# A change to a kernel

A Trainium2 kernel in raw Bass. Each change is traced through the code before it is run; then its result is given, and at the end why.

## The inputs

From the reference program:

~~~python
kernel_name = 'mk_prb_d1_jaxref_r4_dbcecd'
_drawn_inputs = setup_inputs
def setup_inputs(seed: int=0):
    np.random.seed(seed)
    _w = jnp.asarray
    def _L0_attn_setup():
        import jax, jax.numpy as jnp
        import numpy as np
        B, L, D_IN, D_OUT, H, WIN = (1, 512, 256, 256, 16, 64)
        D_H = D_OUT // H
        key = jax.random.key(seed)
        ks = jax.random.split(key, 5)
        s = 0.02
        return {'x': jax.random.normal(ks[0], (B, L, D_IN), dtype=jnp.float32), 'Wq': jax.random.normal(ks[1], (D_IN, D_OUT), dtype=jnp.float32) * s, 'Wk': jax.random.normal(ks[2], (D_IN, D_OUT), dtype=jnp.float32) * s, 'Wv': jax.random.normal(ks[3], (D_IN, D_OUT), dtype=jnp.float32) * s, 'Wo': jax.random.normal(ks[4], (D_OUT, D_IN), dtype=jnp.float32) * s}
    _L0_attn_in = _L0_attn_setup()
    def _L0_ffn_setup():
        import jax, jax.numpy as jnp
        import numpy as np
        EPS = 1e-06
        LN_EPS = 1e-05
        def _absmean_core(W):
            gamma = jnp.mean(jnp.abs(W)) + EPS
            Ws = W / gamma
            Wq = jnp.sign(Ws) * jnp.minimum(jnp.round(jnp.abs(Ws)), 1.0)
            return (Wq, gamma)
        @jax.custom_vjp
        def absmean(W):
            return _absmean_core(W)[0]
        def _absmean_fwd(W):
            Wq, gamma = _absmean_core(W)
            return (Wq, gamma)
        def _absmean_bwd(gamma, g):
            return (g / gamma,)
        absmean.defvjp(_absmean_fwd, _absmean_bwd)
        def layernorm(x, w, b, eps=LN_EPS):
            mu = jnp.mean(x, axis=-1, keepdims=True)
            var = jnp.mean((x - mu) ** 2, axis=-1, keepdims=True)
            return (x - mu) * jax.lax.rsqrt(var + eps) * w + b
        key = jax.random.key(seed)
        k1, k2, k3 = jax.random.split(key, 3)
        d, h = (256, 1024)
        B, T = (8, 512)
        return {'x': jax.random.normal(k1, (B, T, d), jnp.float32), 'W_fc': jax.random.normal(k2, (h, d), jnp.float32), 'ln_w': jnp.ones((h,), jnp.float32), 'ln_b': jnp.zeros((h,), jnp.float32), 'W_proj': jax.random.normal(k3, (d, h), jnp.float32)}
    _L0_ffn_in = _L0_ffn_setup()
    _d = {'L0_attn_x': _L0_attn_in['x'], 'L0_attn_Wq': _L0_attn_in['Wq'], 'L0_attn_Wk': _L0_attn_in['Wk'], 'L0_attn_Wv': _L0_attn_in['Wv'], 'L0_attn_Wo': _L0_attn_in['Wo'], 'L0_ffn_W_fc': _L0_ffn_in['W_fc'], 'L0_ffn_ln_w': _L0_ffn_in['ln_w'], 'L0_ffn_ln_b': _L0_ffn_in['ln_b'], 'L0_ffn_W_proj': _L0_ffn_in['W_proj']}
    _x0 = _d['L0_attn_x']
    _d['L0_attn_x'] = jax.random.normal(jax.random.fold_in(jax.random.key(seed), 1), (8, 512, 256), dtype=_x0.dtype)
    del _x0
    return _d
def setup_inputs(seed=0):
    import zlib
    import numpy as np
    out = dict(_drawn_inputs(seed))
    spreads = {'L0_ffn_ln_w': (1.0, 0.2), 'L0_ffn_ln_b': (0.0, 0.1)}
    factors = {'L0_attn_Wq': 8.0, 'L0_attn_Wk': 8.0, 'L0_attn_Wv': 8.0, 'L0_attn_Wo': 8.0}
    for name, (base, spread) in spreads.items():
        noise = np.random.default_rng([zlib.crc32(name.encode()), seed]).standard_normal(out[name].shape)
        drawn = base * np.exp(spread * noise) if base else spread * noise
        out[name] = jnp.asarray(drawn.astype(out[name].dtype))
    for name, factor in factors.items():
        out[name] = (out[name] * factor).astype(out[name].dtype)
    return out
~~~

## The kernel

This version passes the check below. Parts that the changes do not touch are left out, as marked.

~~~python
import concourse.bass as bass
from concourse import mybir
from contextlib import ExitStack
def attention_and_ternary_ffn(
    nc: bass.Bass,
    x: bass.AP,
    w_q: bass.AP,
    w_k: bass.AP,
    w_v: bass.AP,
    w_o: bass.AP,
    w_fc: bass.AP,
    ln_w: bass.AP,
    ln_b: bass.AP,
    w_proj: bass.AP,
    out: bass.AP,
):
    fp32 = mybir.dt.float32
    fp16 = mybir.dt.float16
    bf16 = mybir.dt.bfloat16
    u32 = mybir.dt.uint32
    ALU = mybir.AluOpType
    ACT = mybir.ActivationFunctionType
    AX = mybir.AxisListType
    P = 128
    NB, L, D = x.shape
    HID = w_fc.shape[1]
    H = 16
    DH = D // H
    W = 64
    NT = L // P
    KD = D // P
    NH = HID // P
    NF = NH // 2
    NJ = L // W
    NP = H // 2
    HALF = NJ // 2
    VC = 2 * DH + 1
    LN_EPS = 1e-5
    EPS = 1e-6
    NEG = -1e38
    SMALLEST = 2.0 ** -100
    ctx = ExitStack()
    with ctx:
        def sb(name, shape, dt):
            return ctx.enter_context(nc.sbuf_tensor(name, shape, dt))
        def sem(name):
            return ctx.enter_context(nc.semaphore(name))
# ... lines 48 to 61 left out
        ntheta = sb("ntheta", [P, 2], fp32)
        exp_scale = sb("exp_scale", [P, 1], fp32)
        attn_scale = sb("attn_scale", [P, 1], fp32)
        crow = sb("crow", [1, 2 * D], fp32)
        csum = sb("csum", [P, 2, D], fp32)
        ident = sb("ident", [P, P], fp32)
        ones = sb("ones", [P, P], fp32)
        expo = sb("expo", [P, NT], fp32)
        onehot = sb("onehot", [P, P], bf16)
        mask_q = sb("mask_q", [P, 2, 4, P], bf16)
        mask_k = sb("mask_k", [P, 2, P], bf16)
        bn6 = sb("bn6", [P, NT, 6], fp32)
        mv = sb("mv", [P, NT, 2], fp32)
        veps = sb("veps", [P, NT], fp32)
        rstd = sb("rstd", [P, NT], fp32)
        xn = sb("xn", [P, NT, D], fp32)
        res = sb("res", [P, NT, D], fp32)
        xt_hi = sb("xt_hi", [P, KD, L], fp16)
        xt_lo = sb("xt_lo", [P, KD, L], fp16)
        qk_split = sb("qk_split", [P, 2, KD, 2, L], fp16)
        q_stack = sb("q_stack", [P, NP, NJ, P], fp16)
        k_stack = sb("k_stack", [P, NP, W + L], fp16)
        v_even = sb("v_even", [P, 2, NT, NP, VC], fp16)
        v_odd = sb("v_odd", [P, 2, NT, NP, VC], fp16)
        gel = sb("gel", [P, NF, 2, L], fp32)
        gsq = sb("gsq", [P, NF, 2, L], fp32)
        fc_raw = gel[:, 0:NF // 2].rearrange("p i a n -> p (i a n)").rearrange("p (k n) -> p k n", k=KD)
        gsum = sb("gsum", [P, 2, 2, L], fp32)
        gsum2 = sb("gsum2", [P, 2, L], fp32)
        g_hi = sb("g_hi", [P, NH, L], fp16)
        g_lo = sb("g_lo", [P, NH, L], fp16)
        negmax = sb("negmax", [P, NJ, NP], fp32)
        mt = sb("mt", [4 * NP, 2, 3, P], bf16)
        mt_left = sb("mt_left", [4 * NP, 2, 2, P], fp32)
        shift = sb("shift", [P, NJ, NP * P], bf16)
        PB = 3
        probs = sb("probs", [P, PB, NP, P], fp32)
        p_parts = sb("p_parts", [P, 2, PB, NP, P], fp16)
        p_hi, p_lo = p_parts[:, 0], p_parts[:, 1]
        flat = p_parts[:].rearrange("p a s u n -> p (a s u n)")
        proj_t32 = flat[:, 0:2 * NH * D].bitcast(fp32).rearrange("p (k n) -> p k n", k=NH)
        below = flat[:, 2 * NH * D:3 * NH * D]
        w_raw = probs[:].rearrange("p s u n -> p (s u n)")[:, 0:4 * KD * D].rearrange("p (a k n) -> p a k n", a=4, k=KD)
        rden = sb("rden", [P, NJ, NP], fp32)
        ctxn = sb("ctxn", [P, NJ, NP, DH], fp32)
        ct_hi = sb("ct_hi", [P, 2, L], fp16)
        ct_lo = sb("ct_lo", [P, 2, L], fp16)
# ... lines 109 to 117 left out
        scratch = nc.dram_tensor("qk_scratch", [2, 2, D, L], fp16, kind="Internal").ap()
        big = [ctx.enter_context(nc.psum_tensor(f"big{i}", [P, 2, 512], fp32)) for i in range(3)]
        small = [ctx.enter_context(nc.psum_tensor(f"small{i}", [P, 512], fp32)) for i in range(2)]
        PER = {}
        def event(name, per, unit=1, ahead=0):
            PER[name] = (sem(name), per * unit, unit, per * unit if ahead else 0)
            return name
        x_loaded = event("x_loaded", 1, 16)
        scratch_written = [event(f"scratch_written{s}", 2, 16) for s in range(2)]
        stacks_loaded = event("stacks_loaded", 16, 16)
        v_shifted = event("v_shifted", 4, 16)
        shift_loaded = [event(f"shift_loaded{h}", 3, 16) for h in range(2)]
        stored = event("stored", NT, 16, ahead=1)
        xt_done = event("xt_done", 1)
        qk_done = event("qk_done", 2)
        v_done = event("v_done", 1)
        fc_done = event("fc_done", NF)
        sa_done = event("sa_done", NJ)
        mt_done = event("mt_done", 2)
        mom_done = event("mom_done", 1)
        proj_done = event("proj_done", NT)
        st_done = event("st_done", NJ)
        pv_done = event("pv_done", NJ)
        ct_done = event("ct_done", 2)
# ... lines 142 to 147 left out
        exp_ready = event("exp_ready", NJ)
        p_hi_ready = event("p_hi_ready", NJ, ahead=1)
# ... lines 150 to 174 left out
        SUMS = 2 * (NF - 1)
        sum_ready = event("sum_ready", SUMS)
        ON_POOL = (5,)
# ... lines 178 to 182 left out
        pool_const = sem("pool_const")
        consts_ready = sem("consts_ready")
        dve_pre = sem("dve_pre")
        red_ready = sem("red_ready")
        red_done = sem("red_done")
        crow_done = sem("crow_done")
        crow_ready = sem("crow_ready")
        csum_done = sem("csum_done")
        onehot_ready = sem("onehot_ready")
        tiles_zeroed = sem("tiles_zeroed")
        shift_filled = sem("shift_filled")
        scales_ready = sem("scales_ready")
        w_hi_ready = sem("w_hi_ready")
        w_ready = sem("w_ready")
        ternary_ready = sem("ternary_ready")
        proj_t_ready = sem("proj_t_ready")
        csum_ready = sem("csum_ready")
        def count(b, name, n):
            _, per, unit, start = PER[name]
            return b * per + (n * unit + start)
        def wait(eng, b, name, n):
            eng.wait_ge(PER[name][0], count(b, name, n))
        def sig(name):
            return PER[name][0], PER[name][2]
        def start_ahead(eng, *names):
            for name in names:
                eng.sem_inc(PER[name][0], PER[name][3])
        FRONT = [("xt", 0), ("qk", 0), ("qk", 1), ("v", 0), ("fc", 0), ("fc", 1), ("fc", 2), ("fc", 3)]
        BOTH = [("sa", 0), ("sa", 1), ("sa", 2), ("sa", 3), ("sa", 4), ("mom", 0), ("mt", 0), ("sa", 5), ("sa", 6), ("sa", 7),
# ... lines 212 to 215 left out
        BACK = [j for j in BOTH if j not in FRONT]
        READ_OUT = {"xt": xt_ready, "qk": qk_ready, "v": v_ready, "fc": gelu_ready, "sa": max_ready,
                    "mt": mt_ready, "mom": moments_ready, "proj": proj_added, "st": p_hi_ready,
                    "pv": ctx_ready, "ct": ct_ready, "wo": y_ready}
        IN_BIG = ("xt", "qk", "v", "fc", "sa", "st")
        slot = {}
# ... lines 222 to 224 left out
        def wait_slot(eng, b, order, i):
            mine = slot[order[i]]
            ahead = [j for j in order[:i] if slot[j] is mine]
            if ahead:
                kind, n = ahead[-1]
                wait(eng, b + 1 if (kind, n) in FRONT and order is not FRONT else b, READ_OUT[kind], n + 1)
            elif order is not FRONT:
                backs = [j for j in BOTH if slot[j] is mine and j not in FRONT]
                fronts = [j for j in BOTH if slot[j] is mine and j in FRONT]
                kind, n = backs[-1]
                assert PER[READ_OUT[kind]][3]
                wait(eng, b, READ_OUT[kind], n + 1 - PER[READ_OUT[kind]][1])
                for kind, n in fronts:
                    wait(eng, b, READ_OUT[kind], n + 1)
        block = ctx.enter_context(nc.Block())
        @block.sync
        def _(sp):
            def load_x(b):
                sp.dma_start(x_in[:], x[b].rearrange("(t p) d -> p t d", p=P)).then_inc(*sig(x_loaded))
            def write_scratch(b, s):
                for part, ready in enumerate((qk_hi_ready, qk_ready)):
                    wait(sp, b, ready, s + 1)
                    sp.dma_start(scratch[s, part].rearrange("(k p) n -> p k n", p=P),
                                 qk_split[:, s, :, part]).then_inc(*sig(scratch_written[s]))
            def load_stack(b, s):
                wait(sp, b, scratch_written[s], 2)
                for half in range(2):
                    for a in range(2):
                        for c in range(2):
                            r = half * 4 * DH + (a * 2 + c) * DH
                            src = scratch[s, a if s == 0 else c].rearrange("(u d i) n -> u d i n", u=2, d=DH)[half]
                            if s == 0:
                                src = src.rearrange("d i (j q) -> d (i j) q", q=W)
                                dst = q_stack[r:r + DH].rearrange("p i j (u q) -> p (i j) u q", u=2)[:, :, half]
                            else:
                                dst = k_stack[r:r + DH, :, W:]
                            sp.dma_start(dst, src).then_inc(*sig(stacks_loaded))
            def shift_values(b):
                for part, ready in enumerate((v_hi_ready, v_ready)):
                    wait(sp, b, ready, 1)
                    sp.dma_start(v_odd[0:W, part, 1:NT], v_even[W:P, part, 0:NT - 1]).then_inc(*sig(v_shifted))
                    sp.dma_start(v_odd[W:P, part], v_even[0:W, part]).then_inc(*sig(v_shifted))
            def load_shift(b, h):
                wait(sp, b, mt_ready, h + 1)
                for c in range(3):
                    sp.dma_start(shift[W + c:W + c + 1, h * HALF:(h + 1) * HALF, :], mt[:, h, c, :]).then_inc(
                        *sig(shift_loaded[h]))
            def store(b, t):
                wait(sp, b, y_ready, t + 1)
                sp.dma_start(out[b, t * P:(t + 1) * P, :], y_out[:, t]).then_inc(*sig(stored))
            load_x(0)
            for i, w in enumerate((w_q, w_k, w_v, w_o)):
                sp.dma_start(w_raw[:, i], w.rearrange("(k p) n -> p k n", p=P)).then_inc(w_loaded, 16)
            sp.dma_start(lnw[:], ln_w).then_inc(ln_loaded, 16)
            sp.dma_start(lnb[:], ln_b).then_inc(ln_loaded, 16)
            sp.dma_start(fc_raw, w_fc.rearrange("(k p) n -> p k n", p=P)).then_inc(fc_loaded, 16)
            sp.dma_start(proj_raw, w_proj.rearrange("(k p) n -> p k n", p=P)).then_inc(fc_loaded, 16)
            start_ahead(sp, stored)
            for s in range(2):
                write_scratch(0, s)
            sp.wait_ge(tiles_zeroed, 1)
            for s in range(2):
                load_stack(0, s)
            shift_values(0)
            wait(sp, 0, res_ready, 1)
            wait(sp, 0, xn_ready, 1)
            load_x(1)
            sp.wait_ge(shift_filled, 1)
            with sp.Fori(0, NB - 1) as b:
                nxt = (b + 2) % NB
                for v in [nxt * (L * D) * 4, b * (L * D) * 4, count(b, st_done, NJ)] + [
                        count(b, mt_ready, h + 1) for h in range(2)] + [
                        count(b, y_ready, t + 1) for t in range(NT)] + [
                        count(b + 1, name, n) for name, n in (
                            (qk_hi_ready, 1), (qk_hi_ready, 2), (qk_ready, 1), (qk_ready, 2), (res_ready, 1),
                            (scratch_written[0], 2), (v_hi_ready, 1), (v_ready, 1), (xn_ready, 1))]:
                    sp.compute_val(v)
                load_shift(b, 0)
                load_shift(b, 1)
                write_scratch(b + 1, 0)
                write_scratch(b + 1, 1)
                wait(sp, b, st_done, NJ)
                load_stack(b + 1, 0)
                load_stack(b + 1, 1)
                wait(sp, b + 1, xn_ready, 1)
                wait(sp, b + 1, res_ready, 1)
                load_x(nxt)
                shift_values(b + 1)
# ... lines 313 to 319 left out
            for t in range(NT):
                store(last, t)
            wait(sp, last, stored, NT)
        @block.gpsimd
        def _(pool):
            g = nc.gpsimd
            steps = [0]
            def step(ins):
                steps[0] += 1
                ins.then_inc(pool_const, 1)
                pool.wait_ge(pool_const, steps[0])
            def token_rstd(b):
                wait(pool, b, veps_ready, 1)
                g.tensor_tensor(rstd[:], veps[:], expo[:], ALU.pow).then_inc(*sig(rstd_ready))
            def hidden_rstd(b):
                wait(pool, b, var_ready, 1)
                g.tensor_tensor(rstd2[:], var2[:], expo[:], ALU.pow).then_inc(*sig(rstd2_ready))
            def residual(b):
                wait(pool, b, x_loaded, 1)
                wait(pool, b, proj_added, 0)
                g.tensor_tensor(res[:], x_in[:], csum[:, 1:2, :].broadcast_to([P, NT, D]), ALU.add).then_inc(
                    *sig(res_ready))
            def hidden_sum(b, n):
                i, kind = n // 2 + 1, n % 2
                src, ready = ((gel, gelu_ready), (gsq, square_ready))[kind]
                wait(pool, b, ready, i + 1)
                if i > 1:
                    wait(pool, b, sum_ready, n - 1)
                first = src[:, 0] if i == 1 else gsum[:, kind]
                g.tensor_tensor(gsum[:, kind], first, src[:, i], ALU.add).then_inc(*sig(sum_ready))
            def lower_part(b, j):
                wait(pool, b, p_hi_ready, j + 1)
                g.tensor_tensor(p_lo[:, j % PB], probs[:, j % PB], p_hi[:, j % PB], ALU.subtract).then_inc(
                    *sig(p_lo_pool))
            step(g.memset(ident[:], 0.0))
            step(g.memset(expo[:], -0.5))
            step(g.affine_select(out=ident[:], in_=ident[:], compare_op=ALU.not_equal, fill=1.0, base=0,
                                 pattern=[[1, P]], channel_multiplier=-1))
            step(g.memset(onehot[:], 0.0))
            oh = onehot[:].rearrange("p (a q) -> p a q", q=W)
            g.affine_select(out=oh, in_=oh, compare_op=ALU.not_equal, fill=1.0, base=0,
                            pattern=[[0, 2], [1, W]], channel_multiplier=-1).then_inc(onehot_ready, 1)
            pool.wait_ge(onehot_ready, 1)
            step(g.memset(q_stack[:].bitcast(u32), 0))
            step(g.memset(k_stack[:, :, 0:W].bitcast(u32), 0))
            token_rstd(0)
            step(g.memset(v_odd[0:W, :, 0], 0.0))
            step(g.memset(v_even[:, 0, :, :, 2 * DH:], 1.0))
            g.memset(v_even[:, 1, :, :, 2 * DH:], 0.0).then_inc(tiles_zeroed, 1)
            pool.wait_ge(tiles_zeroed, 1)
            pool.wait_ge(red_ready, 1)
            g.partition_all_reduce(redall[:, 0:5], red[:, 0:5], P, bass.bass_isa.ReduceOp.max).then_inc(red_done, 1)
            step(g.memset(ones[:], 1.0))
            step(g.memset(mask_q[:], 0.0))
            step(g.memset(mask_k[:], 0.0))
            for m in (mask_q[0:W].rearrange("p f u k -> p (f u) k"), mask_k[0:W]):
                n = m.shape[1]
                step(g.affine_select(out=m, in_=m, compare_op=ALU.is_gt, fill=NEG, base=0,
                                     pattern=[[0, n], [1, P]], channel_multiplier=-1))
                step(g.affine_select(out=m, in_=m, compare_op=ALU.is_ge, fill=NEG, base=W,
                                     pattern=[[0, n], [-1, P]], channel_multiplier=1))
            step(g.memset(mask_q[0:W, 1, :, 0:W], NEG))
            step(g.memset(mask_k[0:W, 1, 0:W], NEG))
            g.memset(mask_k[W:W + 3, :, :], 1.0).then_inc(consts_ready, 1)
            pool.wait_ge(consts_ready, 1)
            pool.wait_ge(red_ready, 2)
            g.partition_all_reduce(redall[:, 5:7], red[:, 5:7], P, bass.bass_isa.ReduceOp.add).then_inc(red_done, 1)
            for n in range(SUMS):
                hidden_sum(0, n)
            pool.wait_ge(csum_ready, 1)
# ... lines 390 to 413 left out
        def _(act):
            s = nc.scalar
            def xt_upper(b):
                wait(act, b, xt_done, 1)
                s.activation(xt_hi[:], slot["xt", 0][:], ACT.Copy).then_inc(*sig(xt_hi_ready))
            def qk_upper(b, i):
                wait(act, b, qk_done, i + 1)
                s.activation(qk_split[:, i, :, 0, :], slot["qk", i][:], ACT.Copy).then_inc(*sig(qk_hi_ready))
            def v_upper(b):
                wait(act, b, v_done, 1)
                s.activation(v_even[:, 0, :, :, 0:2 * DH],
                             slot["v", 0][:].rearrange("p k (t i d) -> p (k t) i d", i=NP, d=2 * DH),
                             ACT.Copy).then_inc(*sig(v_hi_ready))
            def gelu(b, i):
                wait(act, b, fc_done, i + 1)
                s.activation(gel[:, i], slot["fc", i][:], ACT.Gelu).then_inc(*sig(gelu_ready))
            def square(b, i):
                wait(act, b, gelu_ready, i + 1)
                s.activation(gsq[:, i], gel[:, i], ACT.Square).then_inc(*sig(square_ready))
            def exp(b, j):
                wait(act, b, st_done, j + 1)
                if j >= PB:
                    wait(act, b, pv_done, j - PB + 1)
                st = slot["st", j][:].rearrange("p a (u n) -> p (a u) n", n=P)
                s.activation(probs[:, j % PB], st, ACT.Exp, scale=exp_scale[:, 0:1]).then_inc(*sig(exp_ready))
                s.activation(p_hi[:, j % PB], st, ACT.Exp, scale=exp_scale[:, 0:1]).then_inc(*sig(p_hi_ready))
            def context_upper(b, h):
                wait(act, b, ct_done, h + 1)
                s.activation(ct_hi[:].rearrange("p u (j q) -> p j u q", q=W)[:, h * HALF:(h + 1) * HALF],
                             slot["ct", h][:].rearrange("p (j u q) -> p j u q", u=2, q=W),
                             ACT.Copy).then_inc(*sig(ct_hi_ready))
            def gelu_upper(b, i):
                wait(act, b, gelu_ready, i + 1)
                for a in range(2):
                    s.activation(g_hi[:, 2 * i + a], gel[:, i, a], ACT.Copy,
                                 scale=lnw_s[:, 2 * i + a:2 * i + a + 1]).then_inc(*sig(g_hi_ready))
            def both(b, front):
                f = b + 1
# ... lines 452 to 465 left out
                if front:
                    wait(act, b, g_ready, NH)
                    wait(act, b, sum_ready, SUMS)
                    gelu(f, 0)
                context_upper(b, 0)
                if front:
                    gelu(f, 1)
                    wait(act, b, proj_done, NT)
                    gelu_upper(f, 0)
                    square(f, 0)
# ... lines 476 to 482 left out
                if front:
                    gelu_upper(f, 3)
                    wait(act, b, pv_done, NJ)
                    v_upper(f)
                    square(f, 3)
            start_ahead(act, p_hi_ready)
            act.wait_ge(onehot_ready, 1)
            s.activation(shift[:].rearrange("p j (u q) -> p (j u) q", q=W),
                         onehot[:, 0:W].unsqueeze(1).broadcast_to([P, NJ * H, W]), ACT.Copy).then_inc(shift_filled, 1)
            act.wait_ge(scales_ready, 1)
            for i in range(2):
                s.activation(w_hi[:, i], w_raw[:, i], ACT.Copy, scale=inv2[:, i:i + 1]).then_inc(w_hi_ready, 1)
            xt_upper(0)
            for i in range(2, 4):
                s.activation(w_hi[:, i], w_raw[:, i], ACT.Copy, scale=inv2[:, i:i + 1]).then_inc(w_hi_ready, 1)
            qk_upper(0, 0)
            qk_upper(0, 1)
            v_upper(0)
            for i in range(NF):
                gelu(0, i)
                square(0, i)
            act.wait_ge(w_ready, 1)
            for i in range(NF):
                gelu_upper(0, i)
# ... lines 507 to 510 left out
        def _(dve):
            v = nc.vector
            pre = [0]
            def link_pre(ins):
                pre[0] += 1
                ins.then_inc(dve_pre, 1)
                dve.wait_ge(dve_pre, pre[0])
            def link(ins, b, name, n):
                ins.then_inc(*sig(name))
                wait(dve, b, name, n)
            def statistics(b):
                wait(dve, b, x_loaded, 1)
                for t in range(NT):
                    last = v.bn_stats(bn6[:, t], x_in[:, t])
                link(last, b, ln_step, 1)
                v.memset(veps[:], 0.0)
                for t in range(NT):
                    last = v.bn_aggr(mv[:, t], bn6[:, t])
                link(last, b, ln_step, 2)
                v.tensor_scalar(veps[:], mv[:, :, 1], LN_EPS, None, ALU.add).then_inc(*sig(veps_ready))
            def normalize(b):
                wait(dve, b, rstd_ready, 1)
                for t in range(NT):
                    last = v.tensor_scalar(xn[:, t], x_in[:, t], mv[:, t, 0:1], rstd[:, t:t + 1],
                                           ALU.subtract, ALU.mult)
                last.then_inc(*sig(xn_ready))
            def xt_lower(b):
                wait(dve, b, xt_hi_ready, 1)
                v.tensor_tensor(xt_lo[:], slot["xt", 0][:], xt_hi[:], ALU.subtract).then_inc(*sig(xt_ready))
            def qk_lower(b, i):
                wait(dve, b, qk_hi_ready, i + 1)
                v.tensor_tensor(qk_split[:, i, :, 1, :], slot["qk", i][:], qk_split[:, i, :, 0, :],
                                ALU.subtract).then_inc(*sig(qk_ready))
            def v_lower(b):
                wait(dve, b, v_hi_ready, 1)
                v.tensor_tensor(v_even[:, 1, :, :, 0:2 * DH],
                                slot["v", 0][:].rearrange("p k (t i d) -> p (k t) i d", i=NP, d=2 * DH),
                                v_even[:, 0, :, :, 0:2 * DH], ALU.subtract).then_inc(*sig(v_ready))
            def gelu_lower(b, i):
                wait(dve, b, g_hi_ready, 2 * i + 2)
                for a in range(2):
                    v.scalar_tensor_tensor(out=g_lo[:, 2 * i + a], in0=gel[:, i, a],
                                           scalar=lnw_s[:, 2 * i + a:2 * i + a + 1], in1=g_hi[:, 2 * i + a],
                                           op0=ALU.mult, op1=ALU.subtract).then_inc(*sig(g_ready))
            def maximum(b, j):
                wait(dve, b, sa_done, j + 1)
                v.tensor_reduce(negmax[:, j], slot["sa", j][:].rearrange("p a (u k) -> p (a u) k", k=P),
                                AX.X, ALU.max, negate=True).then_inc(*sig(max_ready))
            def split_maxima(b, h):
                wait(dve, b, mt_done, h + 1)
                row = slot["mt", h][0:4 * NP, 0:P]
                link(v.tensor_copy(mt[:, h, 0], row), b, max_step, 3 * h + 1)
                link(v.tensor_tensor(mt_left[:, h, 0], row, mt[:, h, 0], ALU.subtract), b, max_step, 3 * h + 2)
                link(v.tensor_copy(mt[:, h, 1], mt_left[:, h, 0]), b, max_step, 3 * h + 3)
                v.tensor_tensor(mt[:, h, 2], mt_left[:, h, 0], mt[:, h, 1], ALU.subtract).then_inc(*sig(mt_ready))
            def add_halves(b):
                wait(dve, b, sum_ready, SUMS)
                v.tensor_tensor(gsum2[:], gsum[:, :, 0], gsum[:, :, 1], ALU.add).then_inc(*sig(halves_ready))
            def hidden_moments(b):
                wait(dve, b, mom_done, 1)
                v.tensor_scalar(moments[:], slot["mom", 0][:, 0:2 * NT].rearrange("p (t a) -> p t a", a=2),
                                1.0 / HID, None, ALU.mult).then_inc(*sig(moments_ready))
                wait(dve, b, moments_ready, 1)
                link(v.tensor_tensor(msq[:], moments[:, :, 0], moments[:, :, 0], ALU.mult), b, moment_step, 1)
                link(v.tensor_tensor(var2[:], moments[:, :, 1], msq[:], ALU.subtract), b, moment_step, 2)
                v.tensor_scalar(var2[:], var2[:], 0.0, LN_EPS, ALU.max, ALU.add).then_inc(*sig(var_ready))
            def hidden_scales(b):
                wait(dve, b, rstd2_ready, 1)
                v.tensor_scalar(rs2[:], rstd2[:], pow2[:, 4:5], None, ALU.mult)
                link(v.scalar_tensor_tensor(out=nrm2[:], in0=moments[:, :, 0], scalar=-1.0, in1=rstd2[:],
                                            op0=ALU.mult, op1=ALU.mult), b, moment_step, 3)
            def add_projection(b, t):
                wait(dve, b, proj_done, t + 1)
                if t == 0:
                    wait(dve, b, res_ready, 1)
                v.scalar_tensor_tensor(out=y_tmp[:, t], in0=slot["proj", t][:, 0:D], scalar=rs2[:, t:t + 1],
                                       in1=res[:, t], op0=ALU.mult, op1=ALU.add).then_inc(*sig(proj_added))
                wait(dve, b, proj_added, t + 1)
                v.scalar_tensor_tensor(out=y_ffn[:, t], in0=csum[:, 0], scalar=nrm2[:, t:t + 1],
                                       in1=y_tmp[:, t], op0=ALU.mult, op1=ALU.add).then_inc(*sig(ffn_ready))
            def lower_part(b, j):
                if j not in ON_POOL:
                    wait(dve, b, p_hi_ready, j + 1)
                    v.tensor_tensor(p_lo[:, j % PB], probs[:, j % PB], p_hi[:, j % PB], ALU.subtract).then_inc(
                        *sig(p_lo_dve))
            def scale_context(b, j):
                wait(dve, b, pv_done, j + 1)
                pv = slot["pv", j][:, 0:NP * VC].rearrange("p (u c) -> p u c", c=VC)
                v.reciprocal(rden[:, j], pv[:, :, 2 * DH]).then_inc(*sig(rden_ready))
                wait(dve, b, rden_ready, j + 1)
                for a in range(2):
                    part = slice(a * W, (a + 1) * W)
                    last = v.tensor_tensor(ctxn[part, j], pv[part, :, a * DH:(a + 1) * DH],
                                           rden[part, j].unsqueeze(2).broadcast_to([W, NP, DH]), ALU.mult)
                last.then_inc(*sig(ctx_ready))
            def context_lower(b, h):
                wait(dve, b, ct_hi_ready, h + 1)
                v.tensor_tensor(ct_lo[:].rearrange("p u (j q) -> p j u q", q=W)[:, h * HALF:(h + 1) * HALF],
                                slot["ct", h][:].rearrange("p (j u q) -> p j u q", u=2, q=W),
                                ct_hi[:].rearrange("p u (j q) -> p j u q", q=W)[:, h * HALF:(h + 1) * HALF],
                                ALU.subtract).then_inc(*sig(ct_ready))
            def add_attention(b, t):
                wait(dve, b, wo_done, t + 1)
                if t == 0:
                    wait(dve, b, stored, 0)
                    wait(dve, b, ffn_ready, NT)
                v.scalar_tensor_tensor(out=y_out[:, t], in0=slot["wo", t][:, 0:D], scalar=attn_scale[:, 0:1],
                                       in1=y_ffn[:, t], op0=ALU.mult, op1=ALU.add).then_inc(*sig(y_ready))
# ... lines 619 to 683 left out
            dve.wait_ge(ln_loaded, 32)
            v.tensor_reduce(red[:, 4:5], lnw[:], AX.X, ALU.max, apply_absolute_value=True).then_inc(red_ready, 1)
            normalize(0)
            dve.wait_ge(red_done, 1)
# ... lines 688 to 695 left out
            def weight_lower(i):
                dve.wait_ge(w_hi_ready, i + 1)
                v.scalar_tensor_tensor(out=w_lo[:, i], in0=w_raw[:, i], scalar=inv2[:, i:i + 1],
                                       in1=w_hi[:, i], op0=ALU.mult, op1=ALU.subtract).then_inc(w_ready, 1)
# ... lines 700 to 705 left out
            v.tensor_reduce(red[:, 6:7], proj_raw.rearrange("p k n -> p (k n)"), AX.X, ALU.add,
                            apply_absolute_value=True).then_inc(red_ready, 1)
            qk_lower(0, 0)
            weight_lower(2)
# ... lines 710 to 738 left out
        def _(pe):
            mm = nc.tensor.matmul
            PARTS = ((0, 0), (0, 1), (1, 0))
# ... lines 742 to 746 left out
            def job(b, kind, n):
                ps = slot[kind, n]
                if kind == "xt":
                    wait(pe, b, xn_ready, 1)
                    for k in range(KD):
                        for t in range(NT):
# ... lines 753 to 755 left out
                elif kind == "qk":
                    if n == 0:
                        wait(pe, b, xt_ready, 1)
                    for m in range(KD):
                        i = 0
# ... lines 761 to 776 left out
                elif kind == "fc":
                    for a in range(2):
                        m = 2 * n + a
                        i = 0
                        for k in range(KD):
                            for px in range(2):
                                last = mm(ps[:, a], fc_t[:, k, m * P:(m + 1) * P], xt[px][:, k],
                                          start=(i == 0), stop=(i == 2 * KD - 1))
                                i += 1
                    last.then_inc(*sig(fc_done))
                elif kind == "sa":
                    if n == 0:
                        wait(pe, b, stacks_loaded, 16)
                    for a in range(2):
                        mm(ps[:, a], onehot[:], mask_q[:, 1 if n == 0 else 0].rearrange("p u k -> p (u k)"),
                           start=True, stop=False)
                        for u in range(4):
                            i = a * 4 + u
                            last = mm(ps[:, a, u * P:(u + 1) * P], q_stack[:, i, n],
                                      k_stack[:, i, n * W:n * W + P], start=False, stop=(u == 3))
                    last.then_inc(*sig(sa_done))
                elif kind == "mt":
                    wait(pe, b, max_ready, (n + 1) * HALF)
                    nc.tensor.transpose(ps[0:4 * NP, 0:P],
                                        negmax[:, n * HALF:(n + 1) * HALF].rearrange("p j u -> p (j u)"),
                                        ident[:]).then_inc(*sig(mt_done))
                elif kind == "st":
                    if n % HALF == 0:
                        wait(pe, b, shift_loaded[n // HALF], 3)
                    for a in range(2):
                        mm(ps[:, a], mask_k[:, 1 if n == 0 else 0], shift[:, n, a * 512:(a + 1) * 512],
                           start=True, stop=False)
                        for u in range(4):
                            i = a * 4 + u
                            last = mm(ps[:, a, u * P:(u + 1) * P], k_stack[:, i, n * W:n * W + P],
                                      q_stack[:, i, n], start=False, stop=(u == 3))
                    last.then_inc(*sig(st_done))
                elif kind == "mom":
                    wait(pe, b, halves_ready, 1)
                    for t in range(NT):
                        for c in range(2):
                            last = mm(ps[:, 2 * t + c:2 * t + c + 1], gsum2[:, c, t * P:(t + 1) * P],
                                      ones[:, 0:1], start=True, stop=True)
                    last.then_inc(*sig(mom_done))
                elif kind == "proj":
                    if n == 0:
                        wait(pe, b, g_ready, NH)
                    for i in range(NH):
                        for pg in range(2):
# ... lines 826 to 828 left out
                elif kind == "pv":
                    if n in ON_POOL:
                        wait(pe, b, p_lo_pool, ON_POOL.index(n) + 1)
                    else:
                        wait(pe, b, p_lo_dve, n + 1 - sum(j < n for j in ON_POOL))
                    if n == 0:
                        wait(pe, b, v_shifted, 4)
                    vals = v_odd if n % 2 == 0 else v_even
                    for i in range(NP):
# ... lines 838 to 841 left out
                elif kind == "ct":
                    wait(pe, b, ctx_ready, (n + 1) * HALF)
                    for i in range(HALF):
                        last = nc.tensor.transpose(ps[:, i * P:(i + 1) * P],
                                                   ctxn[:, n * HALF + i].rearrange("p u d -> p (u d)"), ident[:])
                    last.then_inc(*sig(ct_done))
                elif kind == "wo":
                    wait(pe, b, ct_ready, n // 2 + 1)
                    i = 0
                    for u in range(2):
# ... lines 852 to 856 left out
            def run(b, order):
                for i, (kind, n) in enumerate(order):
                    wait_slot(pe, b, order, i)
                    job(b + 1 if (kind, n) in FRONT and order is not FRONT else b, kind, n)
            pe.wait_ge(pool_const, 3)
            for i, (kind, n) in enumerate(FRONT):
                if kind == "qk":
                    pe.wait_ge(w_ready, n + 1)
                if kind == "v":
                    pe.wait_ge(w_ready, 3)
                if kind == "fc" and n == 0:
                    pe.wait_ge(ternary_ready, 1)
                wait_slot(pe, 0, FRONT, i)
                job(0, kind, n)
            pe.wait_ge(consts_ready, 1)
            pe.wait_ge(proj_t_ready, 1)
            for c, vec in enumerate((lnw, lnb)):
                for i in range(NH):
                    last = mm(small[0][0:1, c * D:(c + 1) * D], vec[:, i:i + 1], proj_t32[:, i],
                              start=(i == 0), stop=(i == NH - 1))
            last.then_inc(crow_done, 1)
            pe.wait_ge(crow_ready, 1)
            mm(small[1][:], ones[0:1, :], crow[:], start=True, stop=True).then_inc(csum_done, 1)
            pe.wait_ge(csum_ready, 1)
            pe.wait_ge(ternary_ready, 2)
            pe.wait_ge(w_ready, 4)
            with pe.Fori(0, NB - 1) as b:
                run(b, BOTH)
            run(NB - 1, BACK)
_OUT_SHAPE = (8, 512, 256)
def kernel(**inputs):
# ... lines 888 to 892 left out
    def by_pair(w):
        return w.reshape(256, 8, 2, 16).transpose(0, 2, 3, 1).reshape(256, 256)
# ... lines 895 to 907 left out
    for name, a in laid.items():
        a = _np.ascontiguousarray(a)
        arrays[f"in_{name}"] = a
        args.append(nc.dram_tensor(f"in_{name}", a.shape, mybir.dt.from_np(a.dtype), kind="ExternalInput").ap())
    args.append(nc.dram_tensor("out_0", _OUT_SHAPE, mybir.dt.float32, kind="ExternalOutput").ap())
# ... lines 913 to 916 left out
~~~

## The check

Each version is built for the chip and then run in the instruction-level simulator with its race detector on. The run must end, and the outputs must be finite and agree with the reference within bounds. A version can fail by a data race, a semaphore race, a deadlock, NaN or inf, wrong values, a read of memory that it has not written, or a refusal by the build. The simulator fills memory that was never written with NaN and refuses most reads of bytes that still belong to an earlier tile. The race detector takes semaphore waits and drains, with what follows from them, as order. Queue order serves between TensorE's matmuls and transposes, except in the row-tile case below; on another engine it does not order a compute instruction's write after an earlier compute instruction's read, whatever the distance. It also counts as data races, when nothing orders them, two engines on one PSUM bank and 32-partition quadrant, reads included; two matmuls from different row tiles of one tiling mode into one bank and quadrant; and two Pool instructions in which different Q7 cores both read or both write the same 16 partitions, the cores being counted from each operand's start partition. A wait on an engine's compute instruction covers its earlier compute instructions. Most reads of SBUF or PSUM bytes last written under another tensor's name are refused, padding included.

## Change 1, to the kernel above

~~~diff
--- before.py
+++ after.py
@@ -67,7 +67,8 @@
         ident = sb("ident", [P, P], fp32)
         ones = sb("ones", [P, P], fp32)
         expo = sb("expo", [P, NT], fp32)
-        onehot = sb("onehot", [P, P], bf16)
+        onehot = sb("onehot", [P, NP, W], bf16)
+        ones_b = sb("ones_b", [W, P], bf16)
         mask_q = sb("mask_q", [P, 2, 4, P], bf16)
         mask_k = sb("mask_k", [P, 2, P], bf16)
         bn6 = sb("bn6", [P, NT, 6], fp32)
@@ -79,7 +80,7 @@
         xt_hi = sb("xt_hi", [P, KD, L], fp16)
         xt_lo = sb("xt_lo", [P, KD, L], fp16)
         qk_split = sb("qk_split", [P, 2, KD, 2, L], fp16)
-        q_stack = sb("q_stack", [P, NP, NJ, P], fp16)
+        q_stack = sb("q_stack", [P, NP, NJ, W], fp16)
         k_stack = sb("k_stack", [P, NP, W + L], fp16)
         v_even = sb("v_even", [P, 2, NT, NP, VC], fp16)
         v_odd = sb("v_odd", [P, 2, NT, NP, VC], fp16)
@@ -90,10 +91,10 @@
         gsum2 = sb("gsum2", [P, 2, L], fp32)
         g_hi = sb("g_hi", [P, NH, L], fp16)
         g_lo = sb("g_lo", [P, NH, L], fp16)
-        negmax = sb("negmax", [P, NJ, NP], fp32)
+        negmax = sb("negmax", [P, 2, 2, HALF, 4], fp32)
         mt = sb("mt", [4 * NP, 2, 3, P], bf16)
         mt_left = sb("mt_left", [4 * NP, 2, 2, P], fp32)
-        shift = sb("shift", [P, NJ, NP * P], bf16)
+        shift = sb("shift", [W, NJ, NP * W], bf16)
         PB = 3
         probs = sb("probs", [P, PB, NP, P], fp32)
         p_parts = sb("p_parts", [P, 2, PB, NP, P], fp16)
@@ -124,9 +125,9 @@
             return name
         x_loaded = event("x_loaded", 1, 16)
         scratch_written = [event(f"scratch_written{s}", 2, 16) for s in range(2)]
-        stacks_loaded = event("stacks_loaded", 16, 16)
+        stacks_loaded = event("stacks_loaded", 8, 16)
         v_shifted = event("v_shifted", 4, 16)
-        shift_loaded = [event(f"shift_loaded{h}", 3, 16) for h in range(2)]
+        shift_loaded = [event(f"shift_loaded{h}", 6, 16) for h in range(2)]
         stored = event("stored", NT, 16, ahead=1)
         xt_done = event("xt_done", 1)
         qk_done = event("qk_done", 2)
@@ -190,7 +191,7 @@
         csum_done = sem("csum_done")
         onehot_ready = sem("onehot_ready")
         tiles_zeroed = sem("tiles_zeroed")
-        shift_filled = sem("shift_filled")
+        masks_copied = sem("masks_copied")
         scales_ready = sem("scales_ready")
         w_hi_ready = sem("w_hi_ready")
         w_ready = sem("w_ready")
@@ -250,15 +251,15 @@
                 wait(sp, b, scratch_written[s], 2)
                 for half in range(2):
                     for a in range(2):
-                        for c in range(2):
-                            r = half * 4 * DH + (a * 2 + c) * DH
-                            src = scratch[s, a if s == 0 else c].rearrange("(u d i) n -> u d i n", u=2, d=DH)[half]
-                            if s == 0:
-                                src = src.rearrange("d i (j q) -> d (i j) q", q=W)
-                                dst = q_stack[r:r + DH].rearrange("p i j (u q) -> p (i j) u q", u=2)[:, :, half]
-                            else:
-                                dst = k_stack[r:r + DH, :, W:]
-                            sp.dma_start(dst, src).then_inc(*sig(stacks_loaded))
+                        r = half * W + a * 2 * DH
+                        if s == 0:
+                            src = scratch[0, a].rearrange("(u d i) n -> u d (i n)", u=2, d=DH)[half]
+                            src = src.unsqueeze(0).broadcast_to([2, DH, NP * L])
+                            dst = q_stack[r:r + 2 * DH].rearrange("p i j q -> p (i j q)")
+                        else:
+                            src = scratch[1].rearrange("c (u d i) n -> u c d i n", u=2, d=DH)[half]
+                            dst = k_stack[r:r + 2 * DH, :, W:]
+                        sp.dma_start(dst, src).then_inc(*sig(stacks_loaded))
             def shift_values(b):
                 for part, ready in enumerate((v_hi_ready, v_ready)):
                     wait(sp, b, ready, 1)
@@ -267,8 +268,10 @@
             def load_shift(b, h):
                 wait(sp, b, mt_ready, h + 1)
                 for c in range(3):
-                    sp.dma_start(shift[W + c:W + c + 1, h * HALF:(h + 1) * HALF, :], mt[:, h, c, :]).then_inc(
-                        *sig(shift_loaded[h]))
+                    for u in range(2):
+                        row = 32 * u + c
+                        sp.dma_start(shift[row:row + 1, h * HALF:(h + 1) * HALF, :],
+                                     mt[u * 4 * HALF:(u + 1) * 4 * HALF, h, c, :]).then_inc(*sig(shift_loaded[h]))
             def store(b, t):
                 wait(sp, b, y_ready, t + 1)
                 sp.dma_start(out[b, t * P:(t + 1) * P, :], y_out[:, t]).then_inc(*sig(stored))
@@ -280,6 +283,9 @@
             sp.dma_start(fc_raw, w_fc.rearrange("(k p) n -> p k n", p=P)).then_inc(fc_loaded, 16)
             sp.dma_start(proj_raw, w_proj.rearrange("(k p) n -> p k n", p=P)).then_inc(fc_loaded, 16)
             start_ahead(sp, stored)
+            sp.wait_ge(consts_ready, 1)
+            sp.dma_start(mask_q[W:P], mask_q[0:W]).then_inc(masks_copied, 16)
+            sp.dma_start(mask_k[W:P], mask_k[0:W]).then_inc(masks_copied, 16)
             for s in range(2):
                 write_scratch(0, s)
             sp.wait_ge(tiles_zeroed, 1)
@@ -289,7 +295,6 @@
             wait(sp, 0, res_ready, 1)
             wait(sp, 0, xn_ready, 1)
             load_x(1)
-            sp.wait_ge(shift_filled, 1)
             with sp.Fori(0, NB - 1) as b:
                 nxt = (b + 2) % NB
                 for v in [nxt * (L * D) * 4, b * (L * D) * 4, count(b, st_done, NJ)] + [
@@ -356,11 +361,11 @@
             step(g.affine_select(out=ident[:], in_=ident[:], compare_op=ALU.not_equal, fill=1.0, base=0,
                                  pattern=[[1, P]], channel_multiplier=-1))
             step(g.memset(onehot[:], 0.0))
-            oh = onehot[:].rearrange("p (a q) -> p a q", q=W)
-            g.affine_select(out=oh, in_=oh, compare_op=ALU.not_equal, fill=1.0, base=0,
-                            pattern=[[0, 2], [1, W]], channel_multiplier=-1).then_inc(onehot_ready, 1)
+            step(g.affine_select(out=onehot[:], in_=onehot[:], compare_op=ALU.not_equal, fill=1.0, base=0,
+                                 pattern=[[0, NP], [1, W]], channel_multiplier=-1))
+            g.affine_select(out=onehot[:], in_=onehot[:], compare_op=ALU.not_equal, fill=1.0, base=W,
+                            pattern=[[0, NP], [1, W]], channel_multiplier=-1).then_inc(onehot_ready, 1)
             pool.wait_ge(onehot_ready, 1)
-            step(g.memset(q_stack[:].bitcast(u32), 0))
             step(g.memset(k_stack[:, :, 0:W].bitcast(u32), 0))
             token_rstd(0)
             step(g.memset(v_odd[0:W, :, 0], 0.0))
@@ -380,7 +385,7 @@
                                      pattern=[[0, n], [-1, P]], channel_multiplier=1))
             step(g.memset(mask_q[0:W, 1, :, 0:W], NEG))
             step(g.memset(mask_k[0:W, 1, 0:W], NEG))
-            g.memset(mask_k[W:W + 3, :, :], 1.0).then_inc(consts_ready, 1)
+            g.memset(ones_b[:], 1.0).then_inc(consts_ready, 1)
             pool.wait_ge(consts_ready, 1)
             pool.wait_ge(red_ready, 2)
             g.partition_all_reduce(redall[:, 5:7], red[:, 5:7], P, bass.bass_isa.ReduceOp.add).then_inc(red_done, 1)
@@ -434,9 +439,9 @@
                 wait(act, b, st_done, j + 1)
                 if j >= PB:
                     wait(act, b, pv_done, j - PB + 1)
-                st = slot["st", j][:].rearrange("p a (u n) -> p (a u) n", n=P)
-                s.activation(probs[:, j % PB], st, ACT.Exp, scale=exp_scale[:, 0:1]).then_inc(*sig(exp_ready))
-                s.activation(p_hi[:, j % PB], st, ACT.Exp, scale=exp_scale[:, 0:1]).then_inc(*sig(p_hi_ready))
+                st = slot["st", j][:].rearrange("p u (i q) -> p u i q", q=W)
+                s.activation(probs[:, j % PB].rearrange("p i (u q) -> p u i q", u=2), st, ACT.Exp, scale=exp_scale[:, 0:1]).then_inc(*sig(exp_ready))
+                s.activation(p_hi[:, j % PB].rearrange("p i (u q) -> p u i q", u=2), st, ACT.Exp, scale=exp_scale[:, 0:1]).then_inc(*sig(p_hi_ready))
             def context_upper(b, h):
                 wait(act, b, ct_done, h + 1)
                 s.activation(ct_hi[:].rearrange("p u (j q) -> p j u q", q=W)[:, h * HALF:(h + 1) * HALF],
@@ -486,9 +491,6 @@
                     v_upper(f)
                     square(f, 3)
             start_ahead(act, p_hi_ready)
-            act.wait_ge(onehot_ready, 1)
-            s.activation(shift[:].rearrange("p j (u q) -> p (j u) q", q=W),
-                         onehot[:, 0:W].unsqueeze(1).broadcast_to([P, NJ * H, W]), ACT.Copy).then_inc(shift_filled, 1)
             act.wait_ge(scales_ready, 1)
             for i in range(2):
                 s.activation(w_hi[:, i], w_raw[:, i], ACT.Copy, scale=inv2[:, i:i + 1]).then_inc(w_hi_ready, 1)
@@ -554,7 +556,7 @@
                                            op0=ALU.mult, op1=ALU.subtract).then_inc(*sig(g_ready))
             def maximum(b, j):
                 wait(dve, b, sa_done, j + 1)
-                v.tensor_reduce(negmax[:, j], slot["sa", j][:].rearrange("p a (u k) -> p (a u) k", k=P),
+                v.tensor_reduce(negmax[:, j // HALF, :, j % HALF], slot["sa", j][:].rearrange("p u (i k) -> p u i k", k=P),
                                 AX.X, ALU.max, negate=True).then_inc(*sig(max_ready))
             def split_maxima(b, h):
                 wait(dve, b, mt_done, h + 1)
@@ -786,30 +788,37 @@
                     last.then_inc(*sig(fc_done))
                 elif kind == "sa":
                     if n == 0:
-                        wait(pe, b, stacks_loaded, 16)
-                    for a in range(2):
-                        mm(ps[:, a], onehot[:], mask_q[:, 1 if n == 0 else 0].rearrange("p u k -> p (u k)"),
-                           start=True, stop=False)
-                        for u in range(4):
-                            i = a * 4 + u
-                            last = mm(ps[:, a, u * P:(u + 1) * P], q_stack[:, i, n],
-                                      k_stack[:, i, n * W:n * W + P], start=False, stop=(u == 3))
+                        wait(pe, b, stacks_loaded, 8)
+                    for u in range(2):
+                        rows = slice(u * W, (u + 1) * W)
+                        mm(ps[:, u], onehot[rows, 0:2].rearrange("p a q -> p (a q)"),
+                           mask_q[rows, 1 if n == 0 else 0].rearrange("p u k -> p (u k)"), start=True, stop=False)
+                    for i in range(4):
+                        for a in range(2):
+                            for u in range(2):
+                                rows = slice(u * W, (u + 1) * W)
+                                last = mm(ps[a * W:(a + 1) * W, u, i * P:(i + 1) * P], q_stack[rows, 2 * i + a, n],
+                                          k_stack[rows, 2 * i + a, n * W:n * W + P], start=False, stop=(i == 3))
                     last.then_inc(*sig(sa_done))
                 elif kind == "mt":
                     wait(pe, b, max_ready, (n + 1) * HALF)
                     nc.tensor.transpose(ps[0:4 * NP, 0:P],
-                                        negmax[:, n * HALF:(n + 1) * HALF].rearrange("p j u -> p (j u)"),
+                                        negmax[:, n].rearrange("p u j i -> p (u j i)"),
                                         ident[:]).then_inc(*sig(mt_done))
                 elif kind == "st":
                     if n % HALF == 0:
-                        wait(pe, b, shift_loaded[n // HALF], 3)
-                    for a in range(2):
-                        mm(ps[:, a], mask_k[:, 1 if n == 0 else 0], shift[:, n, a * 512:(a + 1) * 512],
-                           start=True, stop=False)
-                        for u in range(4):
-                            i = a * 4 + u
-                            last = mm(ps[:, a, u * P:(u + 1) * P], k_stack[:, i, n * W:n * W + P],
-                                      q_stack[:, i, n], start=False, stop=(u == 3))
+                        wait(pe, b, shift_loaded[n // HALF], 6)
+                    for u in range(2):
+                        mm(ps[:, u], ones_b[32 * u:32 * u + 3], shift[32 * u:32 * u + 3, n], start=True, stop=False)
+                    for u in range(2):
+                        rows = slice(u * W, (u + 1) * W)
+                        mm(ps[:, u], mask_k[rows, 1 if n == 0 else 0], onehot[rows].rearrange("p i q -> p (i q)"),
+                           start=False, stop=False)
+                    for i in range(NP):
+                        for u in range(2):
+                            rows = slice(u * W, (u + 1) * W)
+                            last = mm(ps[:, u, i * W:(i + 1) * W], k_stack[rows, i, n * W:n * W + P],
+                                      q_stack[rows, i, n], start=False, stop=(i == NP - 1))
                     last.then_inc(*sig(st_done))
                 elif kind == "mom":
                     wait(pe, b, halves_ready, 1)
@@ -869,6 +878,7 @@
                 wait_slot(pe, 0, FRONT, i)
                 job(0, kind, n)
             pe.wait_ge(consts_ready, 1)
+            pe.wait_ge(masks_copied, 32)
             pe.wait_ge(proj_t_ready, 1)
             for c, vec in enumerate((lnw, lnb)):
                 for i in range(NH):
~~~

### Trace

1. The hunks in order.
 - Buffers: `onehot` becomes [128, 8, 64], `ones_b` [64, 128] is new, `q_stack` has 64 columns per block, `negmax` is [P, 2, 2, 4, 4], `shift` is [64, 8, 512].
 - Semaphores: `stacks_loaded` 16 to 8, `shift_loaded` 3 to 6 per half, `shift_filled` replaced by `masks_copied`.
 - SP: `load_stack` uses four DMAs per side; `load_shift` writes rows `32*u+c`; `mask_q` and `mask_k` are copied to partitions 64-127; the `shift_filled` wait goes.
 - Pool: a second select on `onehot`; the `q_stack` memset goes; `ones_b` memset raises `consts_ready`.
 - ACT: `exp` re-views its operands; the fill of `shift` goes.
 - DVE: `maximum` writes the new `negmax` index.
 - PE: `sa`, `mt`, `st` are rewritten; a wait on `masks_copied` 32 is added.

2. Space. `q_stack` falls from 16384 to 8192 bytes per partition and `shift` from 16384 to 8192. `onehot` grows by 768 and `ones_b` adds 256. The total shrinks.

3. Pool constants. Does `pool_const` still mean the same? Steps 1-3 are ident, expo, ident select; step 4 is the onehot memset; step 5 was the `q_stack` memset and is now the first onehot select; step 6 is still `k_stack`. The first select puts 1 where q = p, the second (`base=W`) where q = p - 64. Each in-place pass waits on its predecessor through `step`, so no Q7 core runs into the other. PE gets `onehot` through `consts_ready`, raised after `pool.wait_ge(onehot_ready, 1)`. In order.

4. Does any reader need the removed zeros in `q_stack`? The old zero blocks stood for the other half's rows. `load_stack` with s = 0 now writes r = half*64 + a*32 for 32 rows: 0, 32, 64, 96. All 128 partitions and all 4096 columns are written before the first `sa`, which waits `stacks_loaded` 8 (four DMAs for s = 0, four for s = 1). Count agrees.

5. Content of the stacks. For s = 0, the source is [2, 16, 4096] with a zero-step first dim, the destination [32, 4096]; row r + c*16 + d gets part a of query feature d. Column order i, n equals i, j, q since n = 64j + q. For s = 1, the source is [c, d, i, n], the destination [32, 8, 512]; row r + c*16 + d gets part c of the key. These are the old rows `half*64 + (a*2+c)*16 + d`. Each destination element is named once, which the Trainium skill's DMA page asks; a repeated source is allowed there.

6. Do unequal shapes get refused? The passing `load_shift` already sends [32, 128] into [1, 4, 1024], so equal element counts are accepted. The key load's source is written with four dims (2, 16, 8, 512); no printed line shows a four-dim DMA, and the Trainium skill does not say what the builder's limit is. This remains an open risk, not a finding.

7. Mask copies. `sp.wait_ge(consts_ready, 1)` comes before `mask_q[W:P]` and `mask_k[W:P]` are written. The whole-tensor memsets and the selects end in `step` waits before the `ones_b` memset, so both the source bytes and the overwritten bytes are ordered. PE waits 32, the full count of two DMAs. Could the new SP wait close a cycle? Pool needs `veps_ready` (from `x_loaded`) and `red_ready` 1 to reach `consts_ready`. The printed DVE line for it needs `ln_loaded` 32; all those loads are issued above the SP wait. The DVE lines before it are left out; nothing printed ties them to scratch. No cycle is visible.

8. `sa`. Start matmul for u = 0: rows 0-63, lhsT [64, 128], rhs [64, 512], out bank 0. For u = 1: rows 64-127, bank 1. Out[a*64+q, i*128+k] = mask_q[q, k], as wanted. Then i = 0, a = 0, u = 0 writes partitions 0-63, bank 0, columns 0-127, from head index 0; the last, i = 3, a = 1, u = 1, writes partitions 64-127 of bank 1, columns 384-511, index 7. Do two row tiles meet in a bank? Row tile u writes only `ps[..., u, ...]`, one bank each. The start matmul covers the whole bank and all quadrants, so the later non-start ones accumulate, by the PSUM page of the Trainium skill. One increment on the last matmul suffices, as matmuls complete in order (TensorE page).

9. `maximum` and `mt`. Input view [P, 2, 4, 128] reduces to [P, 2, 4], written to `negmax[:, j // 4, :, j % 4]`; for j = 5 that is half 1, position 1. The transpose takes `negmax[:, n]` as 2*4*4 = 32 columns, so row u*16 + j*4 + i, column a*64 + q. Output is [32, 128] as before, and `split_maxima` still fits.

10. `load_shift`. For u = 1, h = 1, source rows 16-31, 2048 elements, go to `shift[32+c, 4:8, :]`, also 4*512. Position within j is i*128 + a*64 + q = (2i+a)*64 + q, which is head index times 64 plus q. Six DMAs per half match `event(..., 6, 16)` and the wait for 6. Only rows 0-2 and 32-34 are ever read, all DMA-written, so removing the ACT fill leaves no unwritten read. Overwriting in the next batch follows `mt_ready` of that batch, whose transpose comes after this batch's `st` matmuls on PE. Ordered.

11. `st`. `ones_b[32*u:32*u+3]` with `shift[32*u:32*u+3, n]`: K = 3, start partitions 0 and 32, legal row positions; `ones_b` rows 0-63 are memset. Bank u gets the three maxima parts over [128, 512]. The mask matmul adds `mask_k[q, k]` at (i, q). The small ones add K·Q at columns i*64: u = 1, i = 7 gives 448-511. All columns are covered.

12. Is bank 1 written from two row tiles? The ones matmul for u = 1 sits on rows 32-63, and the mask and key matmuls on rows 64-127, all into `ps[:, 1]`, all quadrants. The check counts two row tiles of one tiling mode. K = 3 runs as a 32-row tile, K = 64 as a 64-row tile, so the modes differ. Among the 64-row matmuls only row tile 1 writes bank 1; among the 32-row ones only tile 32. The rule as stated does not catch the pair, though it is the nearest thing to a fault here.

13. `exp`. Input [P, 2, 8, 64] reads u, i, q; output `"p i (u q) -> p u i q"` has the same shape and puts the value at i*128 + u*64 + q, the old layout. `lower_part` and `pv` therefore see unchanged data. Three free dims fit the engine's pattern.

14. Reuse of `q_stack` and `k_stack` for batch b + 1 still follows `wait(sp, b, st_done, NJ)`, and the last `st` matmul covers all row tiles by completion order. Nothing is lost there.

15. Weighing. Arithmetic, layouts, counts and start orders agree. Riskiest new access: the bank 1 writes of `st` from rows 32-34 and then 64-127, closed by `ones_b[32 * u:32 * u + 3]` being a 32-row tile against a 64-row one. Second risk is the four-dim key load at build time. The forecast is a pass, with a race on that bank as the first alternative.

Verdict before the run: it passes the check (chance of passing: 66 in 100).

### Result

The version passed the check. It also gave the right result on a Trainium2 chip.

## Why change 1 passed

A near version deadlocked:

~~~text
DeadlockException: Deadlock detected!
simulate(): machine quiescent with 14 timeline(s) still parked — deadlock:
  Core 0: PE waits for SP, SP waits for PL, PL waits for DVE, DVE waits for PE.
  The program has branches, so an instruction said to be still to come may never run.
  Core 0: PE is stuck at I-1197 (EventSemaphore, just before kernel.py:885): masks_copied (Sem168) is 0 and must be >= 32. SP I-91 (DMACopy, kernel.py:296) would add 16, but comes 2 instructions after I-88, where SP is stuck; 1 more instruction would add to it.
  Core 0: SP is stuck at
~~~

From that version to this one:

~~~diff
--- before.py
+++ after.py
@@ -284,4 +284,7 @@
             sp.dma_start(proj_raw, w_proj.rearrange("(k p) n -> p k n", p=P)).then_inc(fc_loaded, 16)
             start_ahead(sp, stored)
+            sp.wait_ge(consts_ready, 1)
+            sp.dma_start(mask_q[W:P], mask_q[0:W]).then_inc(masks_copied, 16)
+            sp.dma_start(mask_k[W:P], mask_k[0:W]).then_inc(masks_copied, 16)
             for s in range(2):
                 write_scratch(0, s)
@@ -293,7 +296,4 @@
             wait(sp, 0, xn_ready, 1)
             load_x(1)
-            sp.wait_ge(consts_ready, 1)
-            sp.dma_start(mask_q[W:P], mask_q[0:W]).then_inc(masks_copied, 16)
-            sp.dma_start(mask_k[W:P], mask_k[0:W]).then_inc(masks_copied, 16)
             with sp.Fori(0, NB - 1) as b:
                 nxt = (b + 2) % NB
~~~

The change could most easily have broken where PE gained `pe.wait_ge(masks_copied, 32)`, which stands before the `crow` and `csum` matmuls. `residual` reads `csum`, and Pool waits `csum_ready` first, so SP's `wait(sp, 0, res_ready, 1)` depends on those matmuls.

The near version issued the two mask DMAs after that wait. Its message gives the cycle: PE waits for SP, SP for Pool, Pool for DVE, DVE for PE, with `masks_copied` at 0 and SP I-91 still behind I-88. The line saying where SP is stuck is cut off; I-88 must be the `res_ready` wait, since PE has passed `pe.wait_ge(consts_ready, 1)`, so `tiles_zeroed` and `consts_ready`, the other Pool signals that SP awaits there, are already raised. The DVE lines that close this cycle on PE are not printed.

This version issues both copies before `write_scratch(0, s)`, after only `sp.wait_ge(consts_ready, 1)`. Pool raises that before it waits for `csum_ready`; it needs `red_ready` 1, which follows `ln_loaded`, whose DMAs SP has already issued. The copies therefore owe nothing to the matmuls that wait for them.

The rule comes from the code and the message: an in-order queue must issue what a consumer awaits before it waits on anything that consumer's later work produces.

The trace in hindsight. The deciding step is 7: it asked whether the SP wait closes a cycle and closed it with the `ln_loaded` loads above. It did not follow `csum` to `res_ready`, the edge that makes the position matter, and step 15 ranked other risks higher. Step 7 also rested on left-out DVE lines; the passing run settles them.

Step 6 is false in "no printed line shows a four-dim DMA": `v_odd[0:W, part, 1:NT]` is [64, 3, 8, 33], though its inner dims are contiguous.

Step 12 rested on a reading of tiling modes; the result settles that these bank 1 writes were accepted in the simulator and gave right values on the chip. The build also accepted the key load of step 6.

To carry over. When a change adds a start-up DMA and a wait for it on a compute engine, check that the issuing queue reaches the DMA before any wait that depends on that engine's work after its own wait.
